# A change to a kernel

A Trainium2 kernel in raw Bass. Each change is traced through the code before it is run; then its result is given, and at the end why.

## The inputs

The reference program's inputs, by name, type and shape:

~~~text
x: float32 [2048, 256]
adj: float32 [2048, 2048]
L0_gnn_Wq: float32 [256, 2048]
L0_gnn_Wk: float32 [256, 2048]
L0_gnn_Wv: float32 [256, 2048]
L0_gnn_Wout: float32 [2048, 256]
L1_gnn_W1: float32 [256, 64]
L1_gnn_W2: float32 [64, 64]
L1_gnn_W3: float32 [256, 64]
L1_gnn_U1: float32 [2, 256, 256]
L1_gnn_U2: float32 [2, 256, 256]
L1_gnn_U3: float32 [2, 256, 256]
L1_gnn_gamma: float32 [256]
L1_gnn_beta: float32 [256]
L2_gnn_W: float32 [256, 256]
L2_gnn_b: float32 [256]
L3_gnn_weight: float32 [256, 256]
~~~

## The kernel

This version passes the check below. Parts that the changes do not touch are left out, as marked.

~~~python
from contextlib import ExitStack
import concourse.bass as bass
from concourse import mybir
F32 = mybir.dt.float32
F16 = mybir.dt.float16
BF16 = mybir.dt.bfloat16
I32 = mybir.dt.int32
U32 = mybir.dt.uint32
ALU = mybir.AluOpType
ACT = mybir.ActivationFunctionType
X = mybir.AxisListType.X
ABSMAX = bass.bass_isa.ReduceOp.absmax
ds = bass.ds
P = 128
N, D, HEADS = 2048, 256, 8
T = N // P
KC = D // P
CH = N // (N // HEADS)
ROWS = N // HEADS
BANK = 512
# ... lines 21 to 28 left out
X_SCALE = 1024.0
# ... lines 30 to 38 left out
class Chain:
    def __init__(self, engine, sem, base=0):
        self.engine, self.sem, self.base, self.n = engine, sem, base, 0
# ... lines 42 to 44 left out
    def wait(self):
        self.engine.wait_ge(self.sem, self.base + self.n)
    def note(self, ins):
        self.n += 1
        ins.then_inc(self.sem, 1)
# ... lines 50 to 53 left out
def in_order(ap):
    return ap.rearrange("d (q p c) -> d c q p", q=2, p=P, c=CH)
# ... lines 56 to 62 left out
def build(nc, a, out):
    g = ExitStack()
    def sb(stack, name, shape, dt=F32):
        return stack.enter_context(nc.sbuf_tensor(name, shape, dt))
    def ps(stack, name, shape, dt=F32):
        return stack.enter_context(nc.psum_tensor(name, shape, dt))
    with g:
        def phase(run, *args, **kwargs):
            own = []
            def sem(name):
                own.append(nc.alloc_semaphore(name))
                return own[-1]
            run(nc, sb, ps, sem, *args, **kwargs)
            nc.clear_and_free_semaphores(own)
            nc.all_engine_barrier()
        bias_d = nc.dram_tensor("bias_scratch", (T, P, BW), F32, kind="Internal").ap()
        at_d = nc.dram_tensor("adjT_scratch", (T, P, 2 * N), F16, kind="Internal").ap()
        x_d = nc.dram_tensor("x_scratch", (P, T, D), F32, kind="Internal").ap()
        acc = sb(g, "acc", [P, T, D])
        ident = sb(g, "ident", [P, P])
        am = sb(g, "am", [P, 4])
        winv = sb(g, "winv", [P, 4])
        sc = sb(g, "sc", [P, 8])
        halfp = sb(g, "halfp", [P, T])
# ... lines 87 to 96 left out
        scales = sb(g, "scales", [P, 4, T])
        ident16 = sb(g, "ident16", [P, P], BF16)
        with ExitStack() as c:
            gb = sb(c, "gamma_beta", [P, 2, D])
            Y = sb(c, "y", [P, T, D])
            XA = acc
            with ExitStack() as c1:
                w1, w3 = sb(c1, "w1", [P, KC, 64]), sb(c1, "w3", [P, KC, 2, 64])
                w2 = sb(c1, "w2", [64, 2, 64])
                phase(prepare, a, deg, scales, ident, ident16, halfp, w1, w2, w3, gb, sc, acc, Y, x_d)
                Xp = [sb(c1, f"x_{n}", [P, T, D], F16) for n in ("hi", "lo")]
                Xf = [sb(c1, f"xf_{n}", [P, T, D], F16) for n in ("hi", "lo")]
                Xb = [sb(c1, f"xb_{n}", [P, T, D], F16) for n in ("hi", "lo")]
                QT, KT = sb(c1, "logit_q", [P, N]), sb(c1, "logit_k", [P, N])
# ... lines 111 to 121 stand in the diff
            Hq = [sb(c, f"h_{n}", [P, T, D], F16) for n in ("hi", "lo")]
            phase(onward, a, Y, acc, x_d, at_d, AT, at_here, ident, halfp, gb, scales, W3, bb, l2_out, l3_in, l3_out, Hq)
            phase(last, AT, at_here, ident, ident16, halfp, W3, bb, acc, Y, Hq, l2_out, l3_in, l3_out, out)
        nc.clear_and_free_semaphores(at_here)
def setup(nc, sb, ps, sem, a, bias_d, acc, ident, am, winv, sc, halfp, WH, WL, hT_hi, hT_lo):
    w_loaded = [sem(f"{w}_loaded") for w in ("wq", "wk", "wv", "wout")]
    x_loaded, rest_loaded = sem("x_loaded"), sem("rest_loaded")
    dve, pool = sem("setup_dve"), sem("setup_pool")
    extremes, largest, powers, w_hi, stats_done = sem("extremes"), sem("largest"), sem("powers"), sem("w_hi"), sem("stats_done")
    rstd_done, centred, rectified, h_tp, h_hi, h_lo = (sem(s) for s in ("rstd_done", "centred", "rectified", "h_tp", "h_hi", "h_lo"))
    ident_made = sem("ident_made")
    with ExitStack() as c:
# ... lines 134 to 141 left out
        with block:
# ... lines 143 to 154 left out
            def _(pl):
                nc.gpsimd.memset(ident[:, :], 0.0).then_inc(pool, 1)
# ... lines 157 to 159 left out
                nc.gpsimd.memset(halfp[:, :], -0.5).then_inc(pool, 1)
# ... lines 161 to 163 left out
                nc.gpsimd.tensor_tensor(rstd[:, :], rstd[:, :], halfp[:, :], ALU.pow).then_inc(rstd_done, 1)
# ... lines 165 to 203 left out
            def _(s):
# ... lines 205 to 208 left out
                for n in range(3):
                    nc.scalar.activation(WH[n][:, :, :], stage[n][:, :, :], ACT.Copy, scale=winv[:, n:n + 1]).then_inc(w_hi, 1)
                for b in range(2 * T // 4):
                    k, t0 = b % KC, b // KC * BANK
                    s.wait_ge(h_tp, b + 1)
                    nc.scalar.activation(hT_hi[:, k, t0:t0 + BANK], tp[b % 2][:, :], ACT.Copy).then_inc(h_hi, 1)
# ... lines 215 to 225 left out
def adjacency(nc, sb, ps, sem, adj, bias_d, at_d, sc, ident, deg):
    loaded = [sem(f"adj_loaded{q}") for q in range(2)]
    (doubled, zeroed, made, dve, tposed, hi_done, lo_done, summed) = (
        sem("adj_" + s) for s in ("doubled", "zeroed", "made", "dve", "tposed", "hi", "lo", "summed"))
    stored = [sem(f"bias_stored{q}") for q in range(2)]
    at_stored = [sem(f"at_stored{q}") for q in range(2)]
    rows = adj.rearrange("(q p c) m -> c q p m", q=2, p=P, c=CH)
    with ExitStack() as c:
# ... lines 234 to 241 left out
        TP = [ps(c, f"adj_tp{n}", [P, BANK]) for n in range(4)]
        FREE = 2
        block = nc.Block()
        with block:
            @block.sync
            def _(sp):
# ... lines 248 to 253 left out
                for q in range(2):
                    sp.dma_start(A[q][:, :], rows[0, q, :, :]).then_inc(loaded[q], 16)
# ... lines 256 to 274 left out
            def _(s):
# ... lines 276 to 285 left out
                with s.Fori(0, CH - 1) as i:
                    for q in range(2):
# ... lines 288 to 290 left out
                        s.dma_start(A[q][:, :], rows[ds(i + 1, 1), q, :, :].rearrange("a p m -> p (a m)")).then_inc(loaded[q], 16)
# ... lines 292 to 294 left out
            def _(v):
# ... lines 296 to 305 left out
                with v.Fori(0, CH) as i:
                    link = Chain(v, dve, i * 16)
                    for q in range(2):
# ... lines 309 to 328 left out
                        nc.vector.tensor_scalar(B[q][:, N:N + 1], B[q][:, N:N + 1], sc[:, 3:4], None, ALU.add).then_inc(made, 1)
                v.wait_ge(lo_done, 4 * T + 4)
                nc.vector.tensor_reduce(deg[:, 1, :], col[:, :, :], X, ALU.add).then_inc(summed, 1)
                nc.vector.tensor_scalar(deg[:, 0, :], twice[:, :], sc[:, 0:1], 0.5, ALU.mult, ALU.mult).then_inc(summed, 1)
def attend(nc, sb, ps, sem, wout, bias_d, acc, ident, winv, sc, WH, WL, hT_hi, hT_lo):
    (wo_loaded, wo_hi_s, wo_lo_s, proj, proj_hi, bank_free, vw_free, scores, logits_read, bias_loaded, maxed, exped,
     hi_s, lo_s, hi_turned, lo_turned, av_done, av_free, chain, ready) = (sem("att_" + s) for s in (
        "wo_loaded", "wo_hi", "wo_lo", "proj", "proj_hi", "bank_free", "vw_free", "scores", "logits_read", "bias_loaded", "maxed",
        "exped", "hi", "lo", "hi_turned", "lo_turned", "av_done", "av_free", "chain", "ready"))
    bias_par = [bias_loaded, sem("att_bias_loaded1")]
# ... lines 339 to 341 left out
    with ExitStack() as c:
        VT = [sb(c, f"vT_{n}", [P, KC, N], F16) for n in ("hi", "lo")]
        QT = [sb(c, f"qT_{n}", [P, KC, N], F16) for n in ("hi", "lo")]
        KT = [sb(c, f"kT_{n}", [P, KC, N], F16) for n in ("hi", "lo")]
# ... lines 346 to 357 left out
        bank = [L[b // 2][:, b % 2 * BANK:(b % 2 + 1) * BANK] for b in range(4)]
# ... lines 359 to 366 left out
        with block:
            @block.sync
            def _(sp):
                def bias(t, par):
# ... lines 371 to 389 left out
                def weights(h):
# ... lines 391 to 519 left out
            def _(v):
# ... lines 521 to 575 left out
                def weights(h):
# ... lines 577 to 680 left out
def onward(nc, sb, ps, sem, a, src, add, shifted_d, at_d, AT, at_here, ident, halfp, gb, scales, W3, bb, l2_out, l3_in, l3_out, Hq):
# ... lines 682 to 684 left out
    asked, powed, aimed, made, tp_s, xt_s, prod_s, cut_s, lo_s, dve = (
        sem("onw_" + s) for s in ("asked", "powed", "aimed", "made", "turned", "xT", "product", "cut", "lo", "dve"))
    QUAD = 4
    QUADS = T // QUAD
    ASKS = ((0, 0), (0, 1), (1, 0), (0, 2), (1, 1), (0, 3), (1, 2), (1, 3))
    with ExitStack() as c:
        w2, wT = sb(c, "l2_w", [P, KC, D]), sb(c, "l2_wT", [P, KC, D])
# ... lines 692 to 696 left out
        xT = [sb(c, f"onw_xT{n}", [P, KC, BANK]) for n in range(2)]
        rest = sb(c, "onw_rest", [P, QUAD, D])
        TP = [[ps(c, f"onw_tp{n}{k}", [P, BANK]) for k in range(KC)] for n in range(2)]
        U = [ps(c, f"onw_u{n}", [P, BANK]) for n in range(2)]
# ... lines 701 to 705 left out
        with block:
# ... lines 707 to 732 left out
            def _(pe):
                def turn(b):
# ... lines 735 to 763 left out
            def _(s):
# ... lines 765 to 774 left out
                def cut(b):
# ... lines 776 to 778 left out
                    for t in range(QUAD * b, QUAD * (b + 1)):
                        nc.scalar.activation(Hq[0][:, t, :], product_of(t), ACT.Copy, scale=l2_in[:, 0, t:t + 1]).then_inc(cut_s, 1)
                        if b:
                            s.wait_ge(lo_s, t - QUAD + 1)
                        nc.scalar.activation(rest[:, t % QUAD, :], product_of(t), ACT.Copy, scale=l2_in[:, 1, t:t + 1]).then_inc(cut_s, 1)
# ... lines 784 to 791 left out
            def _(v):
                link = Chain(v, dve)
                def stats_of(x, b):
                    of = (src, add)[x]
                    tiles = range(QUAD * b, QUAD * (b + 1))
# ... lines 797 to 808 left out
                def onto(b):
# ... lines 810 to 874 left out
def last(nc, sb, ps, sem, AT, at_here, ident, ident16, halfp, W3, bb, acc, spent, Hq, l2_out, l3_in, l3_out, out):
    biased, prod_s, added, asked, powed, aimed, made, tp_s, xt_s, u_s, hi_s, lo_s, sum_s, xs_s, final, stored, dve = (
        sem("last_" + s) for s in ("biased", "product", "added", "asked", "powed", "aimed", "made", "turned", "xT", "weighted", "hi", "lo",
                                   "sum", "xs", "final", "stored", "dve"))
    QUAD = 4
    QUADS = T // QUAD
    EARLY = T - QUAD
    with ExitStack() as c:
# ... lines 883 to 885 left out
        xT = [sb(c, f"l3_xT{n}", [P, KC, BANK]) for n in range(2)]
# ... lines 887 to 890 left out
        TP = [ps(c, f"last_tp{k}", [P, BANK]) for k in range(KC)]
        U = [ps(c, f"last_u{n}", [P, BANK]) for n in range(2)]
# ... lines 893 to 895 left out
        with block:
# ... lines 897 to 903 left out
            def _(pl):
                def bias(tiles):
                    for t in tiles:
                        nc.gpsimd.tensor_tensor(acc[:, t, :], acc[:, t, :], bb[:, :], ALU.add).then_inc(biased, 1)
                for b in range(QUADS):
# ... lines 909 to 914 left out
                    nc.gpsimd.tensor_tensor(rstd[:, q], rstd[:, q], halfp[:, q], ALU.pow).then_inc(powed, 1)
            @block.tensor
            def _(pe):
                def second(t):
# ... lines 919 to 926 left out
                    last.then_inc(prod_s, 1)
                def turn(b):
                    pe.wait_ge(made, QUAD * (b + 1))
                    if b:
                        pe.wait_ge(xt_s, KC * b)
# ... lines 932 to 934 left out
                    last.then_inc(tp_s, 1)
                def weigh(b):
                    pe.wait_ge(xt_s, KC * (b + 1))
# ... lines 938 to 944 left out
                def third(t, tiles):
# ... lines 946 to 950 left out
                    pe.wait_ge(lo_s, tiles[-1] + 1)
# ... lines 952 to 976 left out
            def _(s):
                for b in range(QUADS):
                    s.wait_ge(aimed, b + 1)
                    if b >= 2:
                        s.wait_ge(tp_s, b - 1)
                    for t in range(QUAD * b, QUAD * (b + 1)):
                        nc.scalar.activation(H[b % 2][:, t % QUAD, :], acc[:, t, :], ACT.Relu, bias=minus[:, t:t + 1], scale=rstd[:, t:t + 1]).then_inc(made, 1)
                    s.wait_ge(tp_s, b + 1)
                    if b >= 2:
                        s.wait_ge(u_s, b - 1)
                    for k in range(KC):
                        nc.scalar.activation(xT[b % 2][:, k, :], TP[k][:, :], ACT.Copy).then_inc(xt_s, 1)
                    s.wait_ge(u_s, b + 1)
                    for t in range(QUAD * b, QUAD * (b + 1)):
                        nc.scalar.activation(Gq[0][:, t, :], product_of(t), ACT.Copy, scale=l3_in[:, t:t + 1]).then_inc(hi_s, 1)
# ... lines 992 to 997 left out
            def _(v):
                link = Chain(v, dve)
                def sums(t):
                    v.wait_ge(prod_s, t + 1)
# ... lines 1002 to 1025 left out
                    if t >= QUAD + 2 and t % QUAD == 2:
                        remainder(t // QUAD - 1)
                remainder(QUADS - 1)
                for t in range(T):
# ... lines 1030 to 1036 stand in the diff
    QUAD = 4
    QUADS = T // QUAD
    turn = weight is not None or logits is not None
    with ExitStack() as c:
        if norm:
            stats, mv, rstd = sb(c, name + "_stats", [P, T, 6]), sb(c, name + "_mv", [P, T, 2]), sb(c, name + "_rstd", [P, T])
        if parts:
            rest = sb(c, name + "_rest", [P, T, D])
        if turn:
            xT = [sb(c, f"{name}_xT{n}", [P, KC, BANK]) for n in range(2)]
            TP = [[ps(c, f"{name}_tp{n}{k}", [P, BANK]) for k in range(KC)] for n in range(2)]
        if weight is not None:
            W = sb(c, name + "_w", [P, KC, D])
            U = [ps(c, f"{name}_u{n}", [P, BANK]) for n in range(2)]
        if logits is not None:
            w1, w2, w3, QT, KT = logits
            Q, K = ps(c, name + "_q", [64, BANK]), ps(c, name + "_k", [P, BANK])
            w2x, w3x = w2[:, :, :].rearrange("p a n -> p (a n)"), w3[:, :, :, :].rearrange("p k a n -> p k (a n)")
        block = nc.Block()
        with block:
            if weight is not None:
                @block.sync
                def _(sp):
                    sp.dma_start(W[:, :, :], weight.rearrange("(k p) d -> p k d", p=P)).then_inc(w_loaded, 16)
            @block.gpsimd
            def _(pl):
                if norm:
                    pl.wait_ge(stats_done, 1)
                    nc.gpsimd.tensor_tensor(rstd[:, :], rstd[:, :], halfp[:, :], ALU.pow).then_inc(rstd_done, 1)
                if bias is not None:
                    for t in range(T):
                        pl.wait_ge(centred, t + 1)
                        nc.gpsimd.tensor_tensor(bias[0][:, t, :], bias[0][:, t, :], bias[1][:, :], ALU.add).then_inc(biased, 1)
            if turn:
                @block.tensor
                def _(pe):
# ... lines 1073 to 1086 stand in the diff
                                pe.wait_ge(u_read, QUAD * b)
                            for m in range(QUAD):
                                for k in range(KC):
# ... lines 1090 to 1126 stand in the diff
                                s.wait_ge(u_read, t + 1)
                            elif norm:
                                s.wait_ge(ready, t + 1)
                            nc.scalar.activation(rest[:, t, :], dst[:, t, :], ACT.Copy,
                                                 scale=rows if isinstance(rows, float) else rows[:, t:t + 1]).then_inc(scaled, 1)
            @block.vector
# ... lines 1133 to 1139 stand in the diff
                            if onto is None:
                                nc.vector.tensor_copy(dst[:, t, :], u).then_inc(u_read, 1)
                            else:
                                nc.vector.tensor_tensor(onto[:, t, :], onto[:, t, :], u, ALU.add).then_inc(u_read, 1)
                    if logits is not None:
                        nc.vector.tensor_copy(QT[0:64, b * BANK:(b + 1) * BANK], Q[:, :]).then_inc(q_read, 1)
                        nc.vector.tensor_copy(in_order(KT[:, :])[:, QUAD // 2 * b:QUAD // 2 * (b + 1), :, :],
                                              K[:, :].rearrange("d (c q p) -> d c q p", q=2, p=P)).then_inc(q_read, 1)
                def cut(b):
                    tiles = range(QUAD * b, QUAD * b + QUAD)
                    v.wait_ge(scaled, QUAD * b + QUAD)
                    for t in tiles:
                        link.note(nc.vector.tensor_copy(parts[0][:, t, :], rest[:, t, :]))
                    link.wait()
                    for t in tiles:
                        to = parts[1] if lo_gain is None else rest
                        link.note(nc.vector.tensor_tensor(to[:, t, :], rest[:, t, :], parts[0][:, t, :], ALU.subtract))
                    if lo_gain is not None:
                        link.wait()
                        for t in tiles:
                            link.note(nc.vector.tensor_scalar(parts[1][:, t, :], rest[:, t, :], lo_gain, None, ALU.mult))
                if norm:
                    normalize_stats(nc, v, link, src, stats, mv)
                    nc.vector.tensor_scalar(rstd[:, :], mv[:, :, 1], LN_EPS, None, ALU.add).then_inc(stats_done, 1)
                    v.wait_ge(rstd_done, 1)
                    for t in range(T):
# ... lines 1166 to 1182 stand in the diff
        sem(f"{name}_{s}") for s in ("u_loaded", "at_hi", "at_lo", "s_product", "row_scales", "xs", "xs_hi", "xs_lo", "xs_turned",
                                     "xs_T", "weighted", "y"))
    (scores, peaked, exped, masked_s, rs_s, tp_s, hi_s, rest_s, lo_s, prod_s, out_s, minus_made) = (
        sem(f"{name}_{s}") for s in ("scores", "peaked", "exped", "masked", "kept_inverse", "turned", "hi", "rest", "lo", "product",
# ... lines 1187 to 1192 stand in the diff
    with ExitStack() as c:
        e = sb(c, name + "_e", [P, 2, G, N + 8])
        junk = sb(c, name + "_junk", [P, N + 8])
        eight = sb(c, name + "_eight", [P, 8])
# ... lines 1197 to 1216 left out
        goal = [sb(c, f"{name}_goal{n}", [P, G]) for n in range(2)]
        los, his = ([sb(c, f"{name}_{w}{n}", [P, G]) for n in range(2)] for w in ("lo", "hi"))
        side = sb(c, name + "_side", [P, 2, G])
# ... lines 1220 to 1230 stand in the diff
        PR = [L[1][:, 2 * BANK:2 * BANK + D], SP[:, 0:D]]
        DIFFUSED = ((6, 11, T), (5, 9, 13))[step]
        b_, M, R, tstar, top8, done, x_, y_, z_, Gt, t_, short = (small[:, k, :] for k in range(12))
# ... lines 1234 to 1236 left out
        with block:
            @block.sync
            def _(sp):
                for n, u in enumerate(weights):
                    sp.dma_start(U[:, n, :, :], u.rearrange("(k p) d -> p k d", p=P)).then_inc(u_loaded, 16)
                for t in range(T):
                    if t:
                        sp.wait_ge(s_prod, len(jobs) * t)
                    sp.dma_start(AH[:, :, :].rearrange("p m n -> p (m n)"), at_d[t, :, 0:N]).then_inc(hi_loaded, 16)
                    sp.dma_start(AL[:, :, :].rearrange("p m n -> p (m n)"), at_d[t, :, N:2 * N]).then_inc(lo_loaded, 16)
            @block.tensor
            def _(pe):
                def diffuse_tile(t):
# ... lines 1250 to 1253 left out
                    for g in range(3):
                        if t == DIFFUSED[g]:
                            pe.wait_ge(out_s, G * (g + 1))
                    for n, (rows, _) in enumerate(jobs):
                        o = SP[:, n * D:(n + 1) * D]
                        for x, A_ in enumerate((AH, AL)):
                            for m in range(T):
                                for y_part in rows[:2 - x]:
                                    nc.tensor.matmul(o, A_[:, m, :], y_part[:, m, :], start=(m == x == 0 and y_part is rows[0]), stop=False)
                        for part in rows:
                            last = nc.tensor.matmul(o, ident16[:, :], part[:, t, :], start=False, stop=(part is rows[1]))
                        last.then_inc(s_prod, 1)
                    pe.wait_ge(xs_s, 2 * t + 2)
                    for r in range(2):
                        for k in range(KC):
                            last = nc.tensor.transpose(TP[0][:, r * D + k * P:r * D + (k + 1) * P], xs[:, t % RING, r, k * P:(k + 1) * P], ident[:, :])
                    for k in range(KC if FACTORS == 3 else 0):
                        last = nc.tensor.transpose(TP[1][:, k * P:(k + 1) * P], out[:, t, k * P:(k + 1) * P], ident[:, :])
# ... lines 1272 to 1278 stand in the diff
                                             start=(r == k == 0), stop=False)
                    nc.tensor.matmul(SP[:, 0:D], ident[:, :], y[:, t, :], start=False, stop=True).then_inc(weighted, 1)
                def logits(g, k):
# ... lines 1282 to 1284 left out
                    for b in range(4):
                        last = nc.tensor.matmul(scores_in(i)[:, b * BANK:(b + 1) * BANK], QT[:, i * P:(i + 1) * P], KT[:, b * BANK:(b + 1) * BANK],
                                                start=True, stop=True)
                    last.then_inc(scores, 1)
                def multiply(g, k):
# ... lines 1290 to 1293 left out
                    def turn(q):
# ... lines 1295 to 1298 left out
                        last.then_inc(tp_s, 1)
                    def rest(q):
                        if 4 * i + q:
                            pe.wait_ge(lo_s, 4 * i + q)
                        for m in range(4):
                            nc.tensor.matmul(TP[1][:, m * P:(m + 1) * P], tokens(q, m), ident[:, :], is_transpose=True,
                                             start=(m == 0), stop=False)
                        pe.wait_ge(hi_s, 4 * i + q + 1)
                        nc.tensor.matmul(TP[1], minus16[:, :], PT[0][:, 4 * q:4 * q + 4, :].rearrange("p a b -> p (a b)"),
                                         start=False, stop=True).then_inc(rest_s, 1)
                    def times(q):
                        pe.wait_ge(lo_s, 4 * i + q + 1)
                        for m in range(4 * q, 4 * q + 4):
                            for x, y in ((0, 0), (0, 1), (1, 0)):
                                last = nc.tensor.matmul(PR[k % 2], PT[x][:, m, :], parts[y][:, m, :],
                                                        start=(m == 0 and x == y == 0), stop=(m == T - 1 and x == 1))
                        return last
                    if i == 0:
                        pe.wait_ge(minus_made, 1)
                    if k == 1:
                        pe.wait_ge(y_s, DIFFUSED[g])
                    if i >= 2:
                        pe.wait_ge(out_s, i - 1)
                    turn(0)
                    rest(0)
                    turn(1)
                    rest(1)
                    times(0)
                    turn(2)
                    rest(2)
                    times(1)
                    turn(3)
# ... lines 1331 to 1336 stand in the diff
                        if q == 0:
                            pe.wait_ge(masked_s, i + 1)
                        if k:
# ... lines 1340 to 1342 left out
                        for m in range(4):
                            last = nc.tensor.transpose(L[0][:, q * BANK + m * P:q * BANK + (m + 1) * P],
                                                       in_order(e[:, 1, k, 0:N])[:, (4 * q + m) // 2, (4 * q + m) % 2, :], ident[:, :])
                        last.then_inc(tp_s, 1)
                    for q in range(4):
                        turn(0, q)
                    pe.wait_ge(y_s, T)
                    for k in range(G):
                        i = LAST + k
                        pe.wait_ge(out_s, i - 1)
                        for q in range(4):
                            pe.wait_ge(lo_s, 4 * i + q + 1)
                            for m in range(4 * q, 4 * q + 4):
                                for x, y in ((0, 0), (0, 1), (1, 0)):
                                    last = nc.tensor.matmul(PR[k % 2], PT[x][:, m, :], parts[y][:, m, :],
                                                            start=(m == 0 and x == y == 0), stop=(m == T - 1 and x == 1))
                            if q == 3:
# ... lines 1360 to 1365 stand in the diff
                    logits(1, k)
                    diffuse_tile(k)
                for t in range(G, DIFFUSED[0]):
                    diffuse_tile(t)
                logits(2, 0)
                for k in range(G):
                    multiply(0, k)
                    if k + 1 < G:
# ... lines 1374 to 1379 stand in the diff
                    if k + 1 < G:
# ... lines 1381 to 1390 stand in the diff
                def results(t):
                    if t == 0:
                        s.wait_ge(rsc_s, 2)
                    if step == 0 and t >= RING:
                        s.wait_ge(rest_cut, 2 * (t - RING + 1))
                    s.wait_ge(s_prod, len(jobs) * (t + 1))
                    for r in range(2):
                        n = r if step else 0
                        nc.scalar.activation(xs[:, t % RING, r, :], SP[:, n * D:(n + 1) * D], ACT.Copy, scale=rsc[:, r, t:t + 1]).then_inc(xs_s, 1)
                    if step == 0:
                        s.wait_ge(xs_s, 2 * t + 2)
                        for r, part in enumerate((Xf, Xb)):
                            nc.scalar.activation(part[0][:, t, :], xs[:, t % RING, r, :], ACT.Copy,
                                                 scale=X_SCALE if r == 0 else sc[:, 6:7]).then_inc(parts_s, 1)
                    s.wait_ge(s_tp, t + 1)
                    nc.scalar.activation(xT[:, 0:2 * D], TP[0], ACT.Copy).then_inc(s_xt, 1)
                    if FACTORS == 3:
                        nc.scalar.activation(xT[:, 2 * D:3 * D], TP[1][:, 0:D], ACT.Copy).then_inc(s_xt, 1)
                    s.wait_ge(weighted, t + 1)
                    nc.scalar.activation(y[:, t, :], SP[:, 0:D], ACT.Copy).then_inc(y_s, 1)
# ... lines 1411 to 1415 left out
                def sums(g, n):
# ... lines 1417 to 1419 left out
                    for k in range(G):
                        tile = e[:, g % 2, k, 0:N]
                        for x, (rule, to) in enumerate(((ACT.Relu, excess), (ACT.Sign, signs))):
# ... lines 1423 to 1425 left out
                            nc.scalar.activation(aside[x], tile, rule, bias=minus_t[:, k:k + 1], scale=1.0, accum_out=to[:, k:k + 1]).then_inc(summed, 1)
                    s.wait_ge(summed, before + 2 * G)
                def halves(g, k):
                    i = G * g + k
                    for q in range(4):
                        to = [PT[x][:, 4 * q:4 * q + 4, :].rearrange("p a b -> p (a b)") for x in range(2)]
                        s.wait_ge(tp_s, 4 * i + q + 1)
                        nc.scalar.activation(to[0], TP[0], ACT.Copy, scale=P_SCALE).then_inc(hi_s, 1)
                        s.wait_ge(rest_s, 4 * i + q + 1)
                        nc.scalar.activation(to[1], TP[1], ACT.Copy, scale=P_SCALE).then_inc(lo_s, 1)
                def product(g, k):
                    i = G * g + k
# ... lines 1438 to 1443 stand in the diff
                        s.wait_ge(tp_s, 4 * i + q + 1)
                        nc.scalar.activation(PT[0][:, 4 * q:4 * q + 4, :].rearrange("p a b -> p (a b)"), L[0][:, q * BANK:(q + 1) * BANK], ACT.Copy,
                                             scale=P_SCALE).then_inc(hi_s, 1)
# ... lines 1447 to 1451 left out
                if step:
# ... lines 1453 to 1455 left out
                if step:
# ... lines 1457 to 1461 left out
                if step:
                    sums(2, 0)
                for t in range(DIFFUSED[0], DIFFUSED[1]):
# ... lines 1465 to 1470 stand in the diff
                    product(1, k)
                if step:
                    sums(3, 0)
                for t in range(DIFFUSED[1], DIFFUSED[2]):
# ... lines 1475 to 1490 stand in the diff
                def spread(n):
                    pl.wait_ge(asked, n)
                    link(nc.gpsimd.partition_all_reduce(got[:, :], ask[:, :], P, ABSMAX))
                    nc.gpsimd.tensor_copy(flag[:, :], got[:, :]).then_inc(flagged, 1)
                for n in range((9, 4)[step]):
                    spread(n + 1)
            @block.vector
            def _(v):
# ... lines 1499 to 1513 left out
                def begin(g, tiles):
# ... lines 1515 to 1518 left out
                    v.wait_ge(exped, G * g + tiles[-1] + 1)
# ... lines 1520 to 1602 left out
                def look_tiles(g, ks, behind=None):
# ... lines 1604 to 1609 left out
                    tiles = range(ks.start, ks.stop)
# ... lines 1611 to 1629 left out
                def ask_any(rows, n=0):
                    if rows.free_size() > 1:
                        nc.vector.tensor_reduce(ask[:, n:n + 1], rows, X, ALU.max).then_inc(asked, 1)
                    else:
                        nc.vector.tensor_copy(ask[:, n:n + 1], rows).then_inc(asked, 1)
                def answered(n):
                    v.wait_ge(flagged, n)
                def copies(ks):
                    tiles = range(ks.start, ks.stop)
# ... lines 1639 to 1663 left out
                def inverse(g, ks):
                    kept_sum = rs[:, G * g + ks.start:G * g + ks.stop]
                    link(nc.vector.reciprocal(kept_sum, kept_sum))
                    nc.vector.tensor_scalar(kept_sum, kept_sum, 1.0 / (P_SCALE * X_SCALE), None, ALU.mult).then_inc(rs_s, ks.stop - ks.start)
# ... lines 1668 to 1893 left out
def kernel(**inputs):
# ... lines 1895 to 1900 left out
    for name in _INS:
        a = _np.ascontiguousarray(inputs[name])
        arrays[f"in_{name}_dram"] = a
        args[name] = nc.dram_tensor(f"in_{name}_dram", a.shape, _mybir.dt.from_np(a.dtype), kind="ExternalInput").ap()
# ... lines 1905 to 1908 left out
~~~

## The check

Each version is built for the chip and then run in the instruction-level simulator with its race detector on. The run must end, and the outputs must be finite and agree with the reference within bounds. A version can fail by a data race, a semaphore race, a deadlock, NaN or inf, wrong values, a read of memory that it has not written, or a refusal by the build. The simulator fills memory that was never written with NaN and refuses most reads of bytes that still belong to an earlier tile.

## Change 1, to the kernel above

~~~diff
--- before.py
+++ after.py
@@ -111,11 +111,10 @@
                 for step in range(2):
                     X_ = (Y, XA)[step]
                     phase(refresh, f"qk{step}", acc if step == 0 else XA, X_, ident, halfp, norm=(step == 0),
-                          logits=(w1, w2, w3, QT, KT), parts=Xp, rows=X_SCALE)
+                          logits=(w1, w2, w3, QT, KT), parts=Xp, rows=X_SCALE, first=3 * step)
                     phase(nucleus, f"nuc{step}", QT, KT, Xp, XA, ident,
-                          ([a["L1_gnn_U1"][step], a["L1_gnn_U2"][step]] + [a["L1_gnn_U3"][0]] * step, at_d, scales, ident16, Y, sc,
-                           Xp, Xf, Xb, step))
-                phase(refresh, "u3", XA, XA, ident, halfp, weight=a["L1_gnn_U3"][1], onto=Y)
+                          ([a["L1_gnn_U1"][step], a["L1_gnn_U2"][step]] + [a["L1_gnn_U3"][0], a["L1_gnn_U3"][1]] * step, at_d, scales, ident16, Y, sc,
+                           Xp, Xf, Xb, step), (w1, w2, w3))
             AT = sb(c, "adjT", [P, T, 2, T, P], F16)
             W3, bb = sb(c, "l3_w", [P, KC, D]), sb(c, "l2_bias", [P, D])
             l2_out, l3_in, l3_out = sb(c, "l2_out", [P, 2, T]), sb(c, "l3_in", [P, T]), sb(c, "l3_out", [P, T])
@@ -1030,7 +1029,7 @@
                     v.wait_ge(xs_s, t + 1)
                     nc.vector.tensor_tensor(acc[:, t, :], acc[:, t, :], xs[:, t % QUAD, :], ALU.add).then_inc(final, 1)
 def refresh(nc, sb, ps, sem, name, src, dst, ident, halfp, norm=False, weight=None, onto=None, logits=None,
-            parts=None, rows=None, bias=None, lo_gain=None):
+            parts=None, rows=None, bias=None, lo_gain=None, first=0):
     (stats_done, rstd_done, dve, centred, ready, tp_s, xt_s, prod_s, u_read, q_s, q_read, w_loaded, scaled, biased, w2_s, w2_read) = (
         sem(f"{name}_{s}") for s in ("stats_done", "rstd_done", "dve", "centred", "ready", "turned", "xT", "product", "u_read",
                                      "qk", "qk_read", "w_loaded", "scaled", "biased", "w2", "w2_read"))
@@ -1073,14 +1072,14 @@
                     def turned(b):
                         if norm:
                             pe.wait_ge(ready, QUAD * b + QUAD)
-                        if b >= 2:
-                            pe.wait_ge(xt_s, KC * (b - 1))
+                        if b >= first + 2:
+                            pe.wait_ge(xt_s, KC * (b - first - 1))
                         for k in range(KC):
                             for m in range(QUAD):
                                 last = nc.tensor.transpose(TP[b % 2][k][:, m * P:(m + 1) * P], dst[:, QUAD * b + m, k * P:(k + 1) * P], ident[:, :])
                         last.then_inc(tp_s, 1)
                     def products(b):
-                        pe.wait_ge(xt_s, KC * (b + 1))
+                        pe.wait_ge(xt_s, KC * (b - first + 1))
                         x = xT[b % 2]
                         if weight is not None:
                             if b:
@@ -1090,37 +1089,41 @@
                                     last = nc.tensor.matmul(U[m // 2][:, m % 2 * D:(m % 2 + 1) * D], x[:, k, m * P:(m + 1) * P], W[:, k, :],
                                                             start=(k == 0), stop=(k == 1))
                         if logits is not None:
-                            if b:
-                                pe.wait_ge(q_read, 2 * b)
+                            if b > first:
+                                pe.wait_ge(q_read, 2 * (b - first))
                             for o, w in ((Q, w1[:, :, :]), (K, w3x)):
                                 for k in range(KC):
                                     last = nc.tensor.matmul(o[:, :], w[:, k, :], x[:, k, :], start=(k == 0), stop=(k == 1))
                         last.then_inc(prod_s, 1)
                     if weight is not None:
                         pe.wait_ge(w_loaded, 16)
-                    for b in range(QUADS):
+                    for b in range(first, QUADS):
                         turned(b)
-                        if b:
+                        if b > first:
                             products(b - 1)
                     products(QUADS - 1)
                     if logits is not None:
-                        pe.wait_ge(q_read, 2 * QUADS)
-                        for b in range(QUADS):
+                        pe.wait_ge(q_read, 2 * (QUADS - first))
+                        for b in range(first, QUADS):
                             nc.tensor.matmul(TP[b // 2][b % 2][:, :], w2x, QT[0:64, b * BANK:(b + 1) * BANK],
                                              start=True, stop=True).then_inc(w2_s, 1)
             @block.scalar
             def _(s):
+                def turned_copies(b):
+                    s.wait_ge(tp_s, b - first + 1)
+                    if b >= first + 2:
+                        s.wait_ge(prod_s, b - first - 1)
+                    for k in range(KC):
+                        nc.scalar.activation(xT[b % 2][:, k, :], TP[b % 2][k][:, :], ACT.Copy).then_inc(xt_s, 1)
+                if first:
+                    turned_copies(first)
                 for b in range(QUADS + 2):
                     if norm and b < QUADS:
                         for t in range(QUAD * b, QUAD * b + QUAD):
                             s.wait_ge(centred, t + 1)
                             nc.scalar.activation(dst[:, t, :], dst[:, t, :], ACT.Relu).then_inc(ready, 1)
-                    if turn and 1 <= b <= QUADS:
-                        s.wait_ge(tp_s, b)
-                        if b >= 3:
-                            s.wait_ge(prod_s, b - 2)
-                        for k in range(KC):
-                            nc.scalar.activation(xT[(b - 1) % 2][:, k, :], TP[(b - 1) % 2][k][:, :], ACT.Copy).then_inc(xt_s, 1)
+                    if turn and not first and 1 <= b <= QUADS:
+                        turned_copies(b - 1)
                     if parts and b >= 2:
                         for t in range(QUAD * (b - 2), QUAD * (b - 1)):
                             if weight is not None:
@@ -1133,7 +1136,7 @@
             def _(v):
                 link = Chain(v, dve)
                 def read(b):
-                    v.wait_ge(prod_s, b + 1)
+                    v.wait_ge(prod_s, b - first + 1)
                     if weight is not None:
                         for m in range(QUAD):
                             t, u = QUAD * b + m, U[m // 2][:, m % 2 * D:(m % 2 + 1) * D]
@@ -1166,17 +1169,17 @@
                         nc.vector.tensor_scalar(dst[:, t, :], src[:, t, :], mv[:, t, 0:1], rstd[:, t:t + 1],
                                                 ALU.subtract, ALU.mult).then_inc(centred, 1)
                 for b in range(QUADS):
-                    if turn:
+                    if turn and b >= first:
                         read(b)
                     if parts and b:
                         cut(b - 1)
                 if parts:
                     cut(QUADS - 1)
                 if logits is not None:
-                    for b in range(QUADS):
-                        v.wait_ge(w2_s, b + 1)
+                    for b in range(first, QUADS):
+                        v.wait_ge(w2_s, b - first + 1)
                         nc.vector.tensor_copy(QT[:, b * BANK:(b + 1) * BANK], TP[b // 2][b % 2][:, :]).then_inc(w2_read, 1)
-def nucleus(nc, sb, ps, sem, name, QT, KT, parts, out, ident, diffusion):
+def nucleus(nc, sb, ps, sem, name, QT, KT, parts, out, ident, diffusion, next_logits):
     weights, at_d, scales, ident16, y, sc, Xp, Xf, Xb, step = diffusion
     jobs = [(Xp, 2)] if step == 0 else [(Xf, 1), (Xb, 1)]
     (u_loaded, hi_loaded, lo_loaded, s_prod, rsc_s, xs_s, parts_s, rest_cut, s_tp, s_xt, weighted, y_s) = (
@@ -1187,6 +1190,9 @@
                                      "out", "minus_made"))
     (asked, flagged, pchain) = (sem(f"{name}_{s}") for s in ("asked", "flagged", "pool_chain"))
     (aimed, summed) = (sem(f"{name}_{s}") for s in ("aimed", "summed"))
+    (c_tp, c_xt, c_prod, c_read, c_done) = (sem(f"{name}_{s}") for s in ("after_tp", "after_xT", "after_product", "after_read", "after"))
+    w1, w2, w3 = next_logits
+    w2x, w3x = w2[:, :, :].rearrange("p a n -> p (a n)"), w3[:, :, :, :].rearrange("p k a n -> p k (a n)")
     C = CUTS[step]
     LAST = T - G
     RING = (4, 1)[step]
@@ -1220,11 +1226,13 @@
         aside = [PT[n][:, :, :].rearrange("p a b -> p (a b)") for n in range(2)]
         minus_t, half_t, excess, signs = (sb(c, f"{name}_{w}", [P, G]) for w in ("minus_t", "half_t", "excess", "signs"))
         gap, work = sb(c, name + "_gap", [P, 2, G]), sb(c, name + "_work", [P, 4, G])
-        FACTORS = len(weights)
-        U = sb(c, name + "_u", [P, FACTORS, KC, D])
+        FACTORS = (2, 3)[step]
+        U = sb(c, name + "_u", [P, len(weights), KC, D])
         AH, AL = sb(c, name + "_at_hi", [P, T, P], F16), sb(c, name + "_at_lo", [P, T, P], F16)
         rsc = sb(c, name + "_rsc", [P, 2, T])
         xs, xT = sb(c, name + "_xs", [P, RING, 2, D]), sb(c, name + "_xsT", [P, FACTORS * D])
+        cT = xT if step == 0 else sb(c, name + "_afterT", [P, D])
+        AFTER = (((), range(0, 4), range(4, 6)), (range(0, 4), range(4, 8), range(8, 12)))[step]
         L = [ps(c, f"{name}_l{n}", [P, N]) for n in range(2)]
         TP = [L[1][:, n * BANK:(n + 1) * BANK] for n in range(2)]
         SP = L[1][:, 3 * BANK:4 * BANK]
@@ -1272,7 +1280,7 @@
                     last.then_inc(s_tp, 1)
                     pe.wait_ge(s_xt, (FACTORS - 1) * (t + 1))
                     if t == 0:
-                        pe.wait_ge(u_loaded, 16 * FACTORS)
+                        pe.wait_ge(u_loaded, 16 * len(weights))
                     for r in range(FACTORS):
                         for k in range(KC):
                             nc.tensor.matmul(SP[:, 0:D], xT[:, r * D + k * P:r * D + (k + 1) * P], U[:, r, k, :],
@@ -1331,6 +1339,28 @@
                     rest(3)
                     times(2)
                     times(3).then_inc(prod_s, 1)
+                def after(n):
+                    tiles = (2 * n, 2 * n + 1) if step == 0 else (n,)
+                    pe.wait_ge(out_s, tiles[-1] + 1)
+                    if n:
+                        pe.wait_ge(c_done, n)
+                    for k in range(KC):
+                        for m, t in enumerate(tiles):
+                            o = (k * len(tiles) + m) * P
+                            last = nc.tensor.transpose(TP[0][:, o:o + P], out[:, t, k * P:(k + 1) * P], ident[:, :])
+                    last.then_inc(c_tp, 1)
+                    pe.wait_ge(c_xt, n + 1)
+                    if step:
+                        for k in range(KC):
+                            nc.tensor.matmul(TP[1][:, 0:D], cT[:, k * P:(k + 1) * P], U[:, 3, k, :], start=(k == 0), stop=False)
+                        nc.tensor.matmul(TP[1][:, 0:D], ident[:, :], y[:, n, :], start=False, stop=True).then_inc(c_prod, 1)
+                        return
+                    for o, w in ((TP[1][0:64, 0:D], w1[:, :, :]), (TP[1][:, D:2 * D], w3x)):
+                        for k in range(KC):
+                            last = nc.tensor.matmul(o, w[:, k, :], cT[:, k * D:(k + 1) * D], start=(k == 0), stop=(k == 1))
+                    last.then_inc(c_prod, 1)
+                    pe.wait_ge(c_read, 2 * n + 1)
+                    nc.tensor.matmul(TP[0][:, 0:D], w2x, QT[0:64, n * D:(n + 1) * D], start=True, stop=True).then_inc(c_prod, 1)
                 def last_tiles():
                     def turn(k, q):
                         i = LAST + k
@@ -1360,6 +1390,10 @@
                                 last.then_inc(prod_s, 1)
                             if k + 1 < G:
                                 turn(k + 1, q)
+                        if step and k:
+                            after(i - 1)
+                    if step:
+                        after(T - 1)
                 for k in range(G):
                     logits(0, k)
                 for k in range(G):
@@ -1374,6 +1408,8 @@
                         logits(2, k + 1)
                 for t in range(DIFFUSED[0], DIFFUSED[1]):
                     diffuse_tile(t)
+                for n in AFTER[0]:
+                    after(n)
                 logits(3, 0)
                 for k in range(G):
                     multiply(1, k)
@@ -1381,10 +1417,14 @@
                         logits(3, k + 1)
                 for t in range(DIFFUSED[1], DIFFUSED[2]):
                     diffuse_tile(t)
+                for n in AFTER[1]:
+                    after(n)
                 for k in range(G):
                     multiply(2, k)
                 for t in range(DIFFUSED[2], T):
                     diffuse_tile(t)
+                for n in AFTER[2]:
+                    after(n)
                 last_tiles()
             @block.scalar
             def _(s):
@@ -1438,6 +1478,20 @@
                     s.wait_ge(rs_s, i + 1)
                     s.wait_ge(prod_s, i + 1)
                     nc.scalar.activation(out[:, i, :], PR[k % 2], ACT.Copy, scale=rs[:, i:i + 1]).then_inc(out_s, 1)
+                def after(n):
+                    s.wait_ge(c_tp, n + 1)
+                    if step:
+                        nc.scalar.activation(cT[:, :], TP[0][:, 0:D], ACT.Copy).then_inc(c_xt, 1)
+                        s.wait_ge(c_prod, n + 1)
+                        nc.scalar.activation(y[:, n, :], TP[1][:, 0:D], ACT.Copy).then_inc(c_done, 1)
+                        return
+                    nc.scalar.activation(cT[:, :], TP[0], ACT.Copy).then_inc(c_xt, 1)
+                    s.wait_ge(c_prod, 2 * n + 1)
+                    nc.scalar.activation(QT[0:64, n * D:(n + 1) * D], TP[1][0:64, 0:D], ACT.Copy).then_inc(c_read, 1)
+                    nc.scalar.activation(in_order(KT[:, :])[:, n:n + 1, :, :], TP[1][:, D:2 * D].rearrange("d (c q p) -> d c q p", q=2, p=P),
+                                         ACT.Copy).then_inc(c_read, 1)
+                    s.wait_ge(c_prod, 2 * n + 2)
+                    nc.scalar.activation(QT[:, n * D:(n + 1) * D], TP[0][:, 0:D], ACT.Copy).then_inc(c_done, 1)
                 def last_halves(k):
                     i = LAST + k
                     for q in range(4):
@@ -1465,6 +1519,8 @@
                     results(t)
                 if step:
                     sums(2, 1)
+                for n in AFTER[0]:
+                    after(n)
                 for k in range(G):
                     halves(1, k)
                     exp(3, k)
@@ -1475,16 +1531,24 @@
                     results(t)
                 if step:
                     sums(3, 1)
+                for n in AFTER[1]:
+                    after(n)
                 for k in range(G):
                     halves(2, k)
                     product(2, k)
                 for t in range(DIFFUSED[2], T):
                     results(t)
+                for n in AFTER[2]:
+                    after(n)
                 last_halves(0)
                 for k in range(G):
                     if k + 1 < G:
                         last_halves(k + 1)
                     product(3, k)
+                    if step and k:
+                        after(LAST + k - 1)
+                if step:
+                    after(T - 1)
             @block.gpsimd
             def _(pl):
                 link = Chain(pl, pchain)
~~~

### Trace

1. Hunks, in order.
 - Call site: `first=3 * step`; step 1 gains a fourth weight; `nucleus` receives `(w1, w2, w3)`; the phase `u3` goes.
 - `refresh`: PE, ACT and DVE loops start at quad `first`; the counts of `xt_s`, `q_read`, `prod_s`, `tp_s`, `w2_s` shift by `first`.
 - `nucleus` set-up: five semaphores `c_*`, `FACTORS` fixed, a larger `U`, a new `cT`, the table `AFTER`.
 - `diffuse_tile`: `u_loaded` target is now `16 * len(weights)`.
 - PE `after(n)`: TP[0], TP[1] (banks 0 and 1 of L[1]), cT, QT, y, out.
 - Calls of `after` on PE, and in `last_tiles` for step 1.
 - ACT `after(n)` and its calls: cT, QT, KT, y.

2. `refresh` with first=3 (T=16, QUADS=4). PE: `turned(3)` writes TP[1][0..1] and sets tp_s to 1; no xt_s wait, since 3 < 5. ACT: `turned_copies(3)` waits tp_s 1 and brings xt_s to 2. PE `products(3)` waits xt_s 2 and sets prod_s to 1. DVE reaches `read(3)` at b=3 and waits prod_s 1, giving q_read 2. PE waits q_read 2, then w2x goes into TP[1][1], w2_s=1; DVE waits w2_s 1. ACT's other work (`rest`, `scaled`) follows its copy and waits on nothing of DVE, so the earlier `cut` calls cannot block the cycle. With first=0 the formulas reduce to the old ones. Closed.

3. Do quads 0 to 2 of the next logits get written elsewhere? Step 0 has AFTER = (), 0..3, 4..5: six calls, two tiles each, tiles 0..11, columns 0..1535 of QT. Quad 3 starts at column 1536. KT is written at c=n, q = tile parity, the same mapping as `QUAD // 2 * b` in `read`. Complete. Step 1 runs n = 0..11 from AFTER and 12..15 in `last_tiles`: sixteen tiles, matching the removed `u3`.

4. Operands of `after`, step 0. Transposes go to o=(2k+m)*128, filling TP[0]'s 512 columns; cT is xT, 512 wide. Q takes TP[1][0:64, 0:256], K takes TP[1][:, 256:512]. K's `start=True` clears bits over the bank, but Q's two matmuls are already finished and data is not cleared (the Trainium skill's PSUM page). ACT reads PSUM and writes SBUF, which is legal. U index 3 in step 1 is `L1_gnn_U3[1]`; its load is covered by `u_loaded` 64.

5. Could QT or KT be overwritten while `logits` still reads it? `logits(3, k)` is issued inside `multiply(1, ·)`'s loop, before AFTER[1]. PE finishes matmuls in program order (the TensorE page), so c_prod implies those reads are done. Within `after`, w2x waits `c_read, 2 * n + 1`, and the full QT write waits `c_prod, 2 * n + 2`. Closed.

6. Is y[:, n] ready for step 1? PE waited `y_s, DIFFUSED[g]` in `multiply(g, 1)`: 5 before n=0..3, 9 before 4..7, 13 before 8..11; `y_s, T` before 12..15. out[:, n] is the new product through `out_s, tiles[-1] + 1`. The diffusion's read of the old out[:, t] is past by then: 9, 13 and 16 tiles are diffused ahead of the three AFTER loops. Closed.

7. Entry to `after(n)`: who used TP[0] and TP[1] last? `diffuse_tile` waits s_xt before its weight matmuls, so TP[0] (and TP[1] in step 1) has been read. `multiply` ends after lo_s for q=3. Between calls, `if n: pe.wait_ge(c_done, n)` protects both banks. Entry is safe.

8. Exit from `after(n)`: what protects its last PSUM read? Step 0, n=3. PE issues `nc.tensor.matmul(TP[0][:, 0:D], w2x, ...)`, bringing c_prod to 8. ACT then waits `c_prod, 2 * n + 2` = 8 and reads `TP[0][:, 0:D]` into QT, bringing c_done to 4. c_done 4 is waited for only at the start of `after(4)`, which comes after all of `multiply(2, ·)`.
 PE's next call is `multiply(2, 0)`, i=8. Printed waits before `turn(0)`: `out_s, i - 1` = 7, already met. `turn(0)` fills TP[0], the bank that `halves` reads after tp_s.

9. Could the lines left out in `multiply` and `turn` order this? They are unchanged, so none can name c_done. An indirect order would need an ACT increment issued after the n=3 read. ACT's sequence is `after(3)`, then `halves(2, 0)`, whose first act is waiting tp_s 33, which PE's `turn(0)` itself raises. Between them ACT increments nothing but c_done. Any hi_s, lo_s, exped or out_s value PE may need at that point was raised earlier. A masked_s wait leads to DVE, whose code the diff does not touch and which never sees c_done. No path exists.
 So PE's transposes into bank 0 are unordered with ACT's read of bank 0, in the same quadrants. The PSUM page makes concurrent access by two engines to one bank and quadrant a collision, and overwritten columns would also enter QT.

10. The same exit in step 1: `after(3)` ends with ACT reading `TP[1][:, 0:D]` into y. PE goes on to `logits(3, 0)` and `multiply(1, 0)`; `rest(0)` waits lo_s 16, raised before, and transposes into TP[1] ahead of its hi_s wait. `turn(0)` only touches TP[0], already covered by c_xt. ACT raises hi_s 17 after its y copy, but that wait stands behind the transposes. So TP[1] is exposed there too, and likewise after n=7. After AFTER[2] the next writer of these banks is `after(12)`, which waits c_done 12; in step 0 nothing writes them again.

11. Order at the tail: PE k=1 issues the times for tile 13, turns for k=2, then `after(12)`; ACT does `last_halves(2)`, `product(3, 1)`, `after(12)`. The two sequences match through `after(14)` and `after(15)`. No deadlock. cT sharing xT in step 0 is ordered by c_tp, which follows the diffusion matmuls on PE. The SBUF growth is small (U 2 KiB, cT 1 KiB in step 1) and the total cannot be formed.

12. The index work and counts hold. The fault is the missing order between ACT's final read of TP[0] in `after(3)` and PE's `turn(0)` of `multiply(2, 0)`, met first in step 0, with the TP[1] case following in step 1. It is unordered on every schedule; whether accesses meet in time depends on how late the masked tiles are. The forecast is a data race on PSUM; wrong values would be a later consequence.

Verdict before the run: it fails with a data race (chance of passing: 17 in 100).

### Result

The version failed with a data race.

~~~text
PsumBankConflict: PSUM bank conflict (core 0): PE WRITE(nuc0_l1) and the earlier Activation READ(nuc0_l1) both use PSUM bank 4, partitions 0-31, and nothing orders them: the earlier instruction is Activation instruction #1009 and engine PE is only synchronized with Activation instructions through #1007.
Prior Instruction I-8642 : ACT Activation wait:S[nuc0_after_product]>=8 out=[dt.float32@logit_q_set+768:[[2048, 128], [1, 256]]] in=[dt.float32@nuc0_l1_set:[[2048, 128], [1, 256]], 0, 1, 0] func=ActivationFunctionType.Copy  update:S[nuc0_after]++1
Current Instruction I-7527 :  PE Matmult wait:S[nuc0_hi]>=32 out=[dt.float32@nuc0_l1_set:[[2048, 128], [1, 128]]] in=[dt.float32@ident_set:[[128, 128], [1, 128]], dt.float32@nuc0_e_set:[[16448, 128], [8, 128]]] start_tensor_calc=True stop_tensor_calc=True is_transpose=True tile_size=(128, 128) tile_position=(0, 0) 
~~~

## Trying a fix

Step 8 found it. `I-8642` is the read of `after(3)`: `nuc0_after_product` 8, output at 768 = 3 * 256. `I-7527` is `turn(0)` at i=8, `nuc0_hi` 32. Step 10's TP[1] case has the same missing exit wait; moving the wait to both exits covers every caller.

~~~diff
--- before.py
+++ after.py
@@ -1343,6 +1343,4 @@
                     tiles = (2 * n, 2 * n + 1) if step == 0 else (n,)
                     pe.wait_ge(out_s, tiles[-1] + 1)
-                    if n:
-                        pe.wait_ge(c_done, n)
                     for k in range(KC):
                         for m, t in enumerate(tiles):
@@ -1355,4 +1353,5 @@
                             nc.tensor.matmul(TP[1][:, 0:D], cT[:, k * P:(k + 1) * P], U[:, 3, k, :], start=(k == 0), stop=False)
                         nc.tensor.matmul(TP[1][:, 0:D], ident[:, :], y[:, n, :], start=False, stop=True).then_inc(c_prod, 1)
+                        pe.wait_ge(c_done, n + 1)
                         return
                     for o, w in ((TP[1][0:64, 0:D], w1[:, :, :]), (TP[1][:, D:2 * D], w3x)):
@@ -1362,4 +1361,5 @@
                     pe.wait_ge(c_read, 2 * n + 1)
                     nc.tensor.matmul(TP[0][:, 0:D], w2x, QT[0:64, n * D:(n + 1) * D], start=True, stop=True).then_inc(c_prod, 1)
+                    pe.wait_ge(c_done, n + 1)
                 def last_tiles():
                     def turn(k, q):
~~~

Each call now leaves PE only after `c_done` reaches n + 1, so ACT's reads of both banks precede any later transpose. ACT needs nothing beyond the already issued `c_prod` increment to raise it, so no cycle arises, the tail included. The old entry wait is implied by the previous exit. No memory is added. The remaining risk is a second fault in step 1 or around left-out uses of QT, KT and y, which the first run never reached. Chance of passing: 87 in 100.

The patched version passed the check.

The run confirms that the exit waits remove the reported race and that both steps end within bounds; the patched version was not run on a chip. It cures the fault but adds more order than needed: after `AFTER[2]`, and in `last_tiles` after `after(12)` and `after(13)`, PE now waits for the closing copy before work that, by the printed code, does not touch `TP[0]` or `TP[1]`. With the old entry wait kept, one wait for `c_done` after each of the `AFTER[0]` and `AFTER[1]` loops would order the same pairs. No run tested the step 1 hunk alone.

## Why change 1 failed

The race detector's rule decides: two engines' accesses to one PSUM bank and quadrant need an order. The PSUM page agrees that a TensorE write and a ScalarE read there collide. On a chip an overlap gives error 1004 and wrong data; no run shows whether the two overlap there. Before the change, the last ACT read of `TP[0]` ahead of each `multiply(g, 0)` was in `results`, which PE awaits by `s_xt`.

The trace in hindsight. The forecast was right, and by the reported cause: steps 8 and 9 decided it. The message settles step 9's argument that no left-out line orders the pair; that step rested on unprinted lines but reasoned soundly that unchanged code cannot name `c_done`.

Step 5 has one slip: "`logits(3, k)` is issued inside `multiply(1, ·)`'s loop". `logits(3, 0)` is issued before that loop; only k = 1 to 3 are inside. All still precede `AFTER[1]`, so its closure holds. Step 1 is loose on `refresh`: ACT's loop and DVE's main loop still start at 0, and for a nonzero `first` ACT copies only quad `first`; step 2 follows the code.

Steps 10 and 12 place the `TP[1]` case in step 1 only, but step 0 has it too: `after(3)` makes PE wait for `c_read` 7, the copy of Q, while the copy of K out of `TP[1]` raises `c_read` to 8, which PE does not await before the transposes of `rest(0)` at i=8. The message agrees that PE is synchronized only through #1007, two ACT instructions before the reported read, #1009.

Step 10's second fault, `TP[1]` in step 1, is not shown by the message. The patched version lacks it: there `after(3)` and `after(7)` end with PE waits for `c_done` 4 and 8.

To carry over. When a new block borrows PSUM banks between existing blocks, check its exit as well as its entry: the next access by another engine to each bank, in the same quadrants, must be ordered after the block's last access there. Here the next PE write needs a wait, direct or through another engine, that cannot be met before the last ACT read has finished; a wait inside the block's own next call does not cover other code that comes in between.
